# A change to a kernel

A Trainium2 kernel in raw Bass. Each change is traced through the code before it is run; then its result is given, and at the end why.

## The inputs

From the reference program:

~~~python
kernel_name = 'mk_adaln_attn_ffn_d1_seqx_r8_65ba74'
~~~

The reference program's inputs, by name, type and shape:

~~~text
x: float32 [4, 256, 256]
fside_BxSxS_0: float32 [4, 256, 256]
cond_512: float32 [4, 64]
L0_cond_w: float32 [256]
L0_cond_u: float32 [256]
L0_attn_Wq: float32 [256, 2048]
L0_attn_Wk: float32 [256, 512]
L0_attn_Wv: float32 [256, 512]
L0_attn_Wg: float32 [2048, 4]
L0_attn_Wd: float32 [512, 4]
L0_attn_Wo: float32 [2048, 256]
L0_cond2_w: float32 [256]
L0_cond2_u: float32 [256]
L0_ffn_gate_weight: float32 [64, 256]
L0_ffn_gate_up_weights: float32 [64, 256, 192]
L0_ffn_down_weights: float32 [64, 96, 256]
~~~

## The kernel

This version passes the check below. Parts that the changes do not touch are left out, as marked.

~~~python
from contextlib import ExitStack
import numpy as np
import concourse.bass as bass
from concourse import mybir
ALU = mybir.AluOpType
ACT = mybir.ActivationFunctionType
AX = mybir.AxisListType
F32 = mybir.dt.float32
F32R = mybir.dt.float32r
U32 = mybir.dt.uint32
I32 = mybir.dt.int32
SP_ENGINE = mybir.EngineType.SP
PE_ENGINE = mybir.EngineType.PE
ACT_ENGINE = mybir.EngineType.Activation
DVE_ENGINE = mybir.EngineType.DVE
P = 128
KIB = 1024
SLAB = 219 * KIB + 512
BIG = float(2.0 ** 100)
FLT_MIN = float(np.finfo(np.float32).tiny)
FLT_BIG = 3.0e38
EXP_CAP = 30.0
SIG_CAP = 88.0
BANK = 512
def adaln_attn_ffn(nc, x_t, side_t, cond, wu_t, wq_l, wk_l, wv_l, wq_t, wv_t, wgd_l, wo_l, gw_t, experts, out):
    _, NB, CC, T = side_t.shape
    C = CC * P
    NT = NB * T
    NTB = NT // P
    TB = T // P
    HD = P
    H = wq_l.shape[2] // HD
    KV = wk_l.shape[2] // HD
    G = H // KV
    NE = gw_t.shape[2]
    EW = experts.shape[2]
    I2 = (EW - C) // CC
    I = I2 // 2
    TD = cond.shape[1]
    TOPK = 8
    SCALE = float(HD) ** -0.5
    NU = NB * KV
    RW = C + 4
    CAP = NT
    HALF = NT // 2
    R = P // 2
    MORE = P
    NMORE = CAP // R - 1
    NROW = 10
    NCOPY = 4
    LOADS = 16
    PER = NE // LOADS
    NOUT = 6
    NPAIR = NT * TOPK
    assert C == 256 and T == 256 and G == 4 and NTB == 8 and TOPK == 8
    assert NE + (NT * TOPK - NE) // R <= NE + MORE and NE % (2 * LOADS) == 0
    bias_d = nc.dram_tensor("bias_rows", [NB, KV, T], F32, kind="Internal").ap()
    empty_d = nc.dram_tensor("empty_rows", [NB, KV, T], F32, kind="Internal").ap()
    slot_d = nc.dram_tensor("slot_rows", [NE * CAP, RW], F32, kind="Internal").ap()
    pair_d = nc.dram_tensor("pair_rows", [NPAIR, C], F32, kind="Internal").ap()
    with ExitStack() as ctx:
        slab_base = [0]
        slab = ctx.enter_context(nc.sbuf_tensor("slab", [P, SLAB // 4], F32))
        base = nc.sbuf_base - SLAB
        def at(name, shape, off, dt=F32):
            return nc.alloc_sbuf_tensor_at(name, shape, dt, offset=base + off)
        def sem(name):
            return ctx.enter_context(nc.semaphore(name))
        ps = ctx.enter_context(nc.psum_tensor("ps", [P, 8, BANK], F32))
        o = 0
        def take(n):
            nonlocal o
            r = o
            o += n
            return r
# ... lines 76 to 81 left out
        def tiny(name, shape):
            n = int(np.prod(shape[1:])) * 4
            t = at(name, shape, so[0])
            so[0] += (n + 31) // 32 * 32
            assert so[0] <= small + 2 * KIB + 256
            return t
# ... lines 88 to 181 left out
        before = at("before", [P, 3, NE], row_off)
# ... lines 183 to 231 left out
        cond_in = sem("cond_in")
        cond_exp = sem("cond_exp")
        cond_uv = sem("cond_uv")
        cond_scan = sem("cond_scan")
        cond_sum = sem("cond_sum")
        h_full, h_hi, h_lo = sem("h_full"), sem("h_hi"), sem("h_lo")
        proj_done, proj_hi, proj_lo = sem("proj_done"), sem("proj_hi"), sem("proj_lo")
        gate_exp = sem("gate_exp")
        bias_ready = sem("bias_ready")
        empty_ready = sem("empty_ready")
        rows_stored = sem("rows_stored")
        bm_loaded = [sem("bm_loaded0"), sem("bm_loaded1")]
        em_loaded = [sem("em_loaded0"), sem("em_loaded1")]
        bm_ready = sem("bm_ready")
        scores, logits, exps, recips, norms = (sem(n) for n in ("scores", "logits", "exps", "recips", "norms"))
        pt_done, pt_copied = sem("pt_done"), sem("pt_copied")
        ot_done, ot_copied = sem("ot_done"), sem("ot_copied")
        out_done, x_added = sem("out_done"), sem("x_added")
        zeroed = sem("zeroed")
        sig2_ready, h2_full = sem("sig2_ready"), sem("h2_full")
        rt_logits, rt_shift, rt_exp, rt_pick, rt_comb = (
            sem(n) for n in ("rt_logits", "rt_shift", "rt_exp", "rt_pick", "rt_comb"))
        tri_zero, consts_ready, pad_set, ids_set = sem("tri_zero"), sem("consts_ready"), sem("pad_set"), sem("ids_set")
        h2_turned, x2_turned, rows_x, x2_copied = (sem(n) for n in ("h2_turned", "x2_turned", "rows_x", "x2_copied"))
        pos_done, rows_w, counted, cols_ready, cols_turned, rows_ready = (
            sem(n) for n in ("pos_done", "rows_w", "counted", "cols_ready", "cols_turned", "rows_ready"))
        sent = [sem("sent0"), sem("sent1")]
        last_sent = [sem(f"last_sent{j}") for j in range(TOPK)]
        cols_read = sem("cols_read")
        key_made = sem("key_made")
        wts_ld = [sem(f"wts_ld{i}") for i in range(LOADS)]
        rows_ld = [sem(f"rows_ld{i}") for i in range(NROW)]
        gu_copied, dn_copied = sem("gu_copied"), sem("dn_copied")
        xt_done, xt_copied, gu_done, silu_done, act_ready, at_done, at_copied, dn_done, out_copied, dest_ready = (
            sem(n) for n in ("xt_done", "xt_copied", "gu_done", "silu_done", "act_ready", "at_done", "at_copied", "dn_done",
                             "out_copied", "dest_ready"))
        scattered = [sem(f"scattered{i}") for i in range(NOUT)]
        pe_folded, y_copied = sem("pe_folded"), sem("y_copied")
        summed, y_ready, stored = sem("summed"), sem("y_ready"), sem("stored")
        def round_projs(u):
            b, n = divmod(u, KV)
            r = [("Q", u + 2, i) for i in range(2)] if u + 2 < NU else []
            if b + 1 < NB:
                r += ([("G", b + 1, 0), ("V", b + 1, 0)], [("B", b + 1, 0), ("V", b + 1, 1)], [("K", b + 1, 0)], [("K", b + 1, 1)])[n]
            return r
        first_projs = [("G", 0, 0), ("K", 0, 0), ("K", 0, 1), ("B", 0, 0), ("Q", 0, 0), ("Q", 0, 1),
                       ("V", 0, 0), ("V", 0, 1), ("Q", 1, 0), ("Q", 1, 1)]
        order = {}
        for j in first_projs + [j for u in range(NU) for j in round_projs(u)]:
            order[j] = len(order)
        jobs = [(0, 0), (0, 1), (0, 2), (1, 0), (0, 3), (1, 1), (1, 2), (1, 3)]
        job_no = {j: i for i, j in enumerate(jobs)}
        PARTS = 5
        round_jobs = [(c, b, part) for c, b in jobs[2:] for part in range(PARTS)]
        def round_parts(u):
            return round_jobs[2 * u:2 * u + 1], round_jobs[2 * u + 1:2 * u + 2]
        routed_from = (4, 9, 12)
        block_round = (6, 7, 11, 12, 13, 14)
        def routed(u, step):
            return [b for b, r in enumerate(routed_from) if r + step == u]
        QUICK = NB - 2
        quick_block = lambda t: t // TB == QUICK
        def routed_quick(u, step):
            return [b for b in routed(u, step) if b == QUICK]
        def routed_slow(u, step):
            return [b for b in routed(u, step) if b != QUICK]
        def sent_in(u):
            return [t for t, r in enumerate(block_round) if r == u]
        turned_bank = (5, 6, 4)
        turn_bank = lambda t: 4 if t == NTB - 1 else 3
        sent_ahead = lambda t: 16 * TOPK * (t // 2)
        LAST = (NTB - 2, NTB - 1)
        row_buf = lambda t: 2 if t == NTB - 1 else t % 2
        last_bank = (2, 5)
        HELD = NE - TOPK
        FIXED, EXTRA = NE // 2, MORE // 2
        SEQ = list(range(HELD // 2)) + list(range(FIXED, FIXED + EXTRA)) + list(range(HELD // 2, FIXED))
        NDBL = len(SEQ)
        pair_ld = [[wts_ld[2 * r + h] for h in range(2)] for r in range(TOPK)]
        wts_landing = 16 * (PER // 2)
        pair_landing = wts_landing + 16
        GROUPS = [[d] for d in range(TOPK // 2)] + [[d, d + 1] for d in range(TOPK // 2, NDBL, 2)]
        NG = len(GROUPS)
        group_of = {d: g for g, ds in enumerate(GROUPS) for d in ds}
        FIRST_EXTRA = SEQ.index(FIXED)
        LAST_EXTRA = FIRST_EXTRA + EXTRA - 1
        ROUNDS = [[g] for g in range(TOPK // 2)] + [[g, g + 1] for g in range(TOPK // 2, NG, 2)]
        NR = len(ROUNDS)
        TABLE_AT = 5
        IDLE = (5, 2, 3, 2)
        AHEAD = 8
        late_two = free_scored + 7
        def two_kept(i):
            return wts[:, 2 * i * EW:2 * (i + 1) * EW].rearrange("p (e n) -> p e n", e=2)
        def two_experts(i):
            return experts[2 * i:2 * i + 2].rearrange("e p n -> p e n")
        def out_rows(d):
            return eout_first[:, d] if d < 3 else eout[:, d % NOUT]
        block = ctx.enter_context(nc.Block())
        HB = NTB // 2
        @block.sync
        def _(sp):
            by_batch = lambda a, b: a[:, :, b * T:(b + 1) * T]
            sp.dma_start(by_batch(vT, 0), side_t[:, 0]).then_inc(ld_side[0], 16)
            sp.dma_start(wu[:], wu_t).then_inc(ld_wu, 16)
            sp.dma_start(cond_b[:], cond.rearrange("(o b) d -> o (b d)", o=1).to_broadcast([P, NB * TD])).then_inc(ld_cond, 16)
            sp.dma_start(wgd_sb[:], wgd_l).then_inc(ld_wgd, 16)
            for i in range(KV):
                sp.dma_start(wT[:, i * G:(i + 1) * G], wq_t[:, i * G:(i + 1) * G]).then_inc(ld_wtq[i], 16)
            sp.dma_start(wvT[:], wv_t).then_inc(ld_wvt, 16)
            sp.dma_start(xT[:], x_t).then_inc(ld_x, 16)
            sp.dma_start(wq_raw[:], wq_l).then_inc(ld_wq, 16)
            sp.dma_start(wk[:], wk_l).then_inc(ld_wk, 16)
            sp.dma_start(wv[:], wv_l).then_inc(ld_wv, 16)
            sp.dma_start(by_batch(vT, 1), side_t[:, 1]).then_inc(ld_side[1], 16)
            for b in range(2, NB):
                sp.dma_start(by_batch(vT, b), side_t[:, b]).then_inc(ld_side[b], 16)
            sp.dma_start(gwT[:], gw_t).then_inc(ld_gw, 16)
            sp.dma_start(wo_sb[:], wo_l).then_inc(ld_wo, 16)
            for b in range(NB):
                sp.wait_ge(proj_hi, order[("B", b, 0)] + 1)
                sp.dma_start(bias_d[b].rearrange("n (t p) -> (n t) p", p=P), brow[:]).then_inc(rows_stored, 16)
                sp.wait_ge(empty_ready, b + 1)
                sp.dma_start(empty_d[b].rearrange("n (t p) -> (n t) p", p=P), erow[:]).then_inc(rows_stored, 16)
                sp.wait_ge(rows_stored, 32 * (b + 1))
                if b >= 2:
                    sp.wait_ge(logits, 3 * KV * (b - 1))
                    sp.wait_ge(ot_done, 2 * KV * (b - 1))
                else:
                    sp.wait_ge(gate_mix, 1)
                row = lambda d, n: d[b:b + 1, :, 0:n].to_broadcast([P, KV, n])
                sp.dma_start(bm1[b % 2][:], row(bias_d, T)).then_inc(bm_loaded[b % 2], 16)
                sp.dma_start(bm0[b % 2][:], row(bias_d, P)).then_inc(bm_loaded[b % 2], 16)
                if b < 2:
                    sp.wait_ge(wq_lo, KV - 1 + b)
                sp.dma_start(emp[b % 2][:].bitcast(F32), row(empty_d, P)).then_inc(em_loaded[b % 2], 16)
                if b == 0:
                    sp.wait_ge(zeroed, 1)
                    first_rows = slot_d.rearrange("(e r) c -> r e c", e=NE)[0:R]
                    sp.dma_start(first_rows, zero[0:R].unsqueeze(1).to_broadcast([R, NE, RW])).then_inc(zeroed, 16)
            def load_two(i):
                sp.dma_start(two_kept(i), two_experts(i)).then_inc(wts_ld[2 * i // PER], 16)
            def load_rows(d, first):
                if d >= NROW:
                    sp.wait_ge(dest_ready, group_of[d - NROW] + 1)
                for h in range(2):
                    sp.dma_start(xrow[d % NROW][h * R:(h + 1) * R], slot_d[first[h], :]).then_inc(rows_ld[d % NROW], 16)
            sp.wait_ge(proj_done, len(order))
            for i in range(free_projected):
                load_two(i)
            sp.wait_ge(scores, 3 * NU)
            for i in range(free_projected, free_scored):
                load_two(i)
            sp.wait_ge(h2_full, NB)
            sp.wait_ge(out_done, NB + TB)
            for i in range(free_scored, late_two):
                load_two(i)
            for i in range(2):
                sp.wait_ge(sent[i], sent_ahead(LAST[i]))
            base_of = {}
            for d in range(NDBL):
                if d < TOPK // 2:
                    sp.wait_ge(last_sent[2 * d], 16 * len(LAST))
                    sp.wait_ge(last_sent[2 * d + 1], 16 * len(LAST))
                if d == 3:
                    sp.wait_ge(x2_turned, NTB // 2)
                j = SEQ[d]
                if j < FIXED:
                    load_rows(d, [slice((2 * j + h) * CAP, (2 * j + h) * CAP + R) for h in range(2)])
                else:
                    m = j - FIXED
                    if m == 0:
                        sp.wait_ge(rows_ready, 1)
                    if m % AHEAD == 0:
                        _, r16 = nc.values_load_multi_w_load_instructions(
                            t_rows[0:1, 2 * m:2 * (m + AHEAD)], engines=[SP_ENGINE], min_val=0, max_val=NE * CAP - R,
                            skip_runtime_bounds_check_because="each is 0 or an expert's base plus at most its row count less one tile")
                        for k in range(AHEAD):
                            base_of[m + k] = r16[2 * k:2 * k + 2]
                    load_rows(d, [bass.ds(r, R) for r in base_of[m]])
            sp.wait_ge(dn_done, group_of[LAST_EXTRA] + 1)
            for r in range(TOPK):
                last = NDBL - TOPK // 2 + r // 2
                if r % 2 == 0:
                    for i in range(NOUT) if r == 0 else [last % NOUT]:
                        sp.wait_ge(scattered[i], 16 * len(range(i, last + 1, NOUT)))
                k = TOPK - 1 - r
                for h in range(2):
# ... lines 420 to 430 left out
        def _(pool):
# ... lines 432 to 437 left out
            def f32(a):
                return a.bitcast(F32)
            def cond_products(job):
                n = job_no[job]
                b = job[1]
                pool.wait_ge(cond_exp, n + 1)
                nc.gpsimd.tensor_tensor(eukv[:], euk[:], vT[:, :, b * T:(b + 1) * T], ALU.mult).then_inc(cond_uv, 1)
            def cond_sums(job):
                n = job_no[job]
                pool.wait_ge(cond_scan, n + 1)
                pool.wait_ge(cond_uv, n + 1)
                nc.gpsimd.tensor_tensor(df[:], df[:], euk[:], ALU.add).then_inc(cond_sum, 1)
                nc.gpsimd.tensor_tensor(nf[:], nf[:], eukv[:], ALU.add).then_inc(cond_sum, 1)
            def masks(b):
                pool.wait_ge(bm_loaded[b % 2], 32 * (b // 2 + 1))
                for m in (bm0[b % 2][:], bm1[b % 2][:, :, P:T]):
                    nc.gpsimd.affine_select(out=m, in_=m, compare_op=ALU.is_ge, fill=BIG, base=0,
                                            pattern=[[0, KV], [-1, P]], channel_multiplier=1).then_inc(bm_ready, 1)
            def number_rows(t):
                r = rows[t % 2]
                if sent_ahead(t):
                    pool.wait_ge(sent[t % 2], sent_ahead(t))
                nc.gpsimd.iota(r[:, :, C + 1], pattern=[[NT, TOPK]], base=t, channel_multiplier=NTB,
                               allow_small_or_imprecise_dtypes=True).then_inc(ids_set, 1)
                pool.wait_ge(ids_set, t + 1)
                pool.wait_ge(rows_x, t + 1)
# ... lines 464 to 473 left out
            def send_rows(t, picks):
                r = rows[t % 2]
                for k in picks:
                    pool.wait_ge(rows_w, t * TOPK + k + 1)
                    nc.gpsimd.indirect_dma_start(
                        out=slot_d, out_offset=bass.IndirectOffsetOnAxis(ap=pair_slot[:, t, k:k + 1], axis=0),
                        in_=r[:, k, :], in_offset=None).then_inc(sent[t % 2], 16)
            def wq_low(n):
                pool.wait_ge(wq_hi, n + 1)
                w = slice(n * G * HD, (n + 1) * G * HD)
                nc.gpsimd.tensor_tensor(wql[:, :, w], wq_raw[:, :, w], f32(wqh[:, :, w]), ALU.subtract).then_inc(wq_lo, 1)
# ... lines 485 to 497 left out
            for u in range(NU):
                b, n = divmod(u, KV)
                for slot in round_parts(u):
                    for c, jb, part in slot:
                        if part == 0:
                            cond_products((c, jb))
                        if part == 2:
# ... lines 505 to 508 left out
                            cond_sums((c, jb))
                if n == 1 and b + 1 < NB:
                    masks(b + 1)
                if u == KV:
# ... lines 513 to 556 left out
        def _(act):
            seq = [0]
            def link(ins):
                seq[0] += 1
                ins.then_inc(act_seq, 1)
                act.wait_ge(act_seq, seq[0])
# ... lines 563 to 592 left out
            def cond_exps(job):
                act.wait_ge(cond_in, job_no[job] + 1)
                nc.scalar.activation(ek[:], ek[:], ACT.Exp)
                nc.scalar.activation(euk[:], euk[:], ACT.Exp).then_inc(cond_exp, 1)
            def h_hi_part(b):
                act.wait_ge(h_full, b + 1)
                copy(hh[:, b % 2], hf[:, b % 2]).then_inc(h_hi, 1)
            def normalise(u):
                act.wait_ge(recips, u + 1)
                for lg, c in ((lg0, 0), (lg1, G)):
                    for h in range(G):
                        t = lg[u % 2][:, h, :]
                        ins = copy(t, t, rinv[:, u % 2, c + h:c + h + 1])
                    ins.then_inc(norms, 1)
# ... lines 607 to 616 left out
            def load_table(func, i):
                nc.scalar.activation(scrap[:, i:i + 1], tf[:, 0:1], func)
            def route_sig(b):
                act.wait_ge(x_added, b + 1)
                act.wait_ge(cond_uv, job_no[(1, b)] + 1)
                act.wait_ge(cond_scan, job_no[(1, b)] + 1)
                s_ = slice(b * T, (b + 1) * T)
                nc.scalar.activation(vT[:, :, s_], xT[:, :, s_], ACT.Sigmoid).then_inc(sig2_ready, 1)
            def sig_block(i):
                act.wait_ge(x_added, NB + i)
                act.wait_ge(cond_uv, job_no[(1, NB - 1)] + 1)
                act.wait_ge(cond_scan, job_no[(1, NB - 1)] + 1)
                s_ = slice(LAST[i] * P, (LAST[i] + 1) * P)
                nc.scalar.activation(vT[:, :, s_], xT[:, :, s_], ACT.Sigmoid).then_inc(sig2_ready, 1)
            def route_exp(b):
                act.wait_ge(rt_shift, b + (TB if b == NB - 1 else 1))
                nc.scalar.activation(rl[:], rl[:], ACT.Exp).then_inc(rt_exp, 1)
            def fill_rows(t):
                act.wait_ge(pad_set, 2)
                act.wait_ge(h2_turned, t + 1)
                if t == LAST[1]:
                    act.wait_ge(pt_done, 3 * NU)
                elif sent_ahead(t):
                    act.wait_ge(sent[t % 2], sent_ahead(t))
                copy(rows[row_buf(t)][:, :, 0:C], ps[:, turn_bank(t), 0:C].unsqueeze(1).to_broadcast([P, TOPK, C])).then_inc(rows_x, 1)
# ... lines 642 to 652 left out
            def wq_high(n):
                act.wait_ge(ld_wq, 16)
                w = slice(n * G * HD, (n + 1) * G * HD)
                copy(wqh[:, :, w], wq_raw[:, :, w]).then_inc(wq_hi, 1)
# ... lines 657 to 676 left out
            for u in range(NU):
# ... lines 678 to 690 left out
                for c, jb, part in early:
                    if part == 0:
                        cond_exps((c, jb))
                    if part == 4 and c == 0:
                        h_hi_part(jb)
                for b in routed(u, 0):
# ... lines 697 to 720 left out
                for c, jb, part in late:
                    if part == 0:
                        cond_exps((c, jb))
                    if part == 4 and c == 0:
                        h_hi_part(jb)
            load_table(ACT.Sigmoid, 0)
# ... lines 727 to 733 left out
            def copy_turned(a):
                n = len(GROUPS[a])
                act.wait_ge(at_done, a + 1)
                if a >= 2:
                    act.wait_ge(dn_done, a - 1)
                copy(aT[a % 2][0:I, 0:n, :], ps[0:I, 4 + a % 2, 0:n * P].rearrange("p (k t) -> p k t", k=n)).then_inc(at_copied, 1)
            def silu(u):
                n = len(GROUPS[u])
                act.wait_ge(gu_done, u + 1)
                if u >= 1:
                    act.wait_ge(act_ready, u)
                nc.scalar.activation(sact[:, 0:n, :], ps[:, 2 + u % 2, 0:n * I2].rearrange("p (k i) -> p k i", k=n)[:, :, 0:I],
                                     ACT.Silu).then_inc(silu_done, 1)
            def copy_out(a):
                d, n = GROUPS[a][0], len(GROUPS[a])
                act.wait_ge(dn_done, a + 1)
                act.wait_ge(dest_ready, a + 1)
                for x in GROUPS[a]:
                    if x >= NOUT:
# ... lines 753 to 758 left out
            def load_two(i):
                if i == free_kept:
                    act.wait_ge(rows_ready, 1)
                nc.scalar.dma_start(two_kept(i), two_experts(i)).then_inc(wts_ld[2 * i // PER], 16)
# ... lines 763 to 786 left out
            next_two = late_two
            for g in range(NR + 2):
                us = ROUNDS[g - 1] if 1 <= g <= NR else []
                outs = ROUNDS[g - 2] if g >= 2 else []
                if g == 3:
                    act.wait_ge(rows_ld[3], 32)
# ... lines 793 to 795 left out
                for a in outs:
                    copy_turned(a)
                for u in us:
                    silu(u)
                for a in outs:
                    copy_out(a)
                for u in us:
                    copy_down(u)
                if g > 2:
                    for i in range(next_two, min(next_two + len(outs), FIXED)):
                        load_two(i)
                        next_two += 1
# ... lines 808 to 811 left out
        def _(dve):
            seq = [0]
            def link(ins):
                seq[0] += 1
                ins.then_inc(dve_seq, 1)
                dve.wait_ge(dve_seq, seq[0])
            V = nc.vector
# ... lines 819 to 854 left out
            def rev(a):
                return a[:, ::-1]
            def scan_back(c, b, cc):
                dd = decay[:, c, cc, b:b + 1].to_broadcast([P, T])
                V.tensor_tensor_scan(out=rev(nb_[:, cc, 0:T]), data0=dd, data1=rev(ekv[:, cc, :]), initial=0.0, op0=ALU.mult, op1=ALU.add)
                return V.tensor_tensor_scan(out=rev(db_[:, cc, 0:T]), data0=dd, data1=rev(ek[:, cc, :]), initial=0.0, op0=ALU.mult, op1=ALU.add)
            def join_scans(c, b, scanned):
                link(scanned)
                for cc in range(CC):
                    dd = decay[:, c, cc, b:b + 1]
                    V.scalar_tensor_tensor(out=nf[:, cc, :], in0=nb_[:, cc, 1:T + 1], scalar=dd, in1=nf[:, cc, :], op0=ALU.mult, op1=ALU.add)
                    ins = V.scalar_tensor_tensor(out=df[:, cc, :], in0=db_[:, cc, 1:T + 1], scalar=dd, in1=df[:, cc, :], op0=ALU.mult, op1=ALU.add)
                ins.then_inc(cond_scan, 1)
            def h_lo_part(b):
                dve.wait_ge(h_hi, b + 1)
                V.tensor_tensor(hl[:, b % 2], hf[:, b % 2], f32(hh[:, b % 2]), ALU.subtract).then_inc(h_lo, 1)
# ... lines 871 to 919 left out
            def row_sums(u):
                dve.wait_ge(exps, 3 * u + 3)
                link(V.scalar_tensor_tensor(out=rsum[:, u % 2, 0:G], in0=mneg[:, u % 2, 0:G], scalar=float(T - P) / BIG,
                                            in1=rsum[:, u % 2, 0:G], op0=ALU.mult, op1=ALU.add))
                V.reciprocal(rinv[:, u % 2, :], rsum[:, u % 2, :]).then_inc(recips, 1)
            wide = lambda a: a.unsqueeze(2).to_broadcast([P, TB, NE])
            route_ps = ps[:, 2, 0:TB * NE].rearrange("p (t e) -> p t e", t=TB)
            def route_h(b):
                dve.wait_ge(sig2_ready, b + 1)
                s_ = slice(b * T, (b + 1) * T)
                V.tensor_tensor(vT[:, :, s_], vT[:, :, s_], sig[:, :, s_], ALU.mult).then_inc(h2_full, 1)
            def route_shift(b):
                dve.wait_ge(rt_logits, b + 1)
                link(V.tensor_reduce(rmx[:], route_ps, AX.X, ALU.max))
                V.tensor_tensor(rl[:], route_ps, wide(rmx[:]), ALU.subtract).then_inc(rt_shift, 1)
# ... lines 935 to 952 left out
            def route_key(b):
                dve.wait_ge(pos_done, b + 1)
                V.scalar_tensor_tensor(out=key[:], in0=route_ps, scalar=1.0, in1=e_base[:].unsqueeze(1).to_broadcast([P, TB, NE]),
                                       op0=ALU.add, op1=ALU.add).then_inc(key_made, 1)
                dve.wait_ge(key_made, b + 1)
                link(V.tensor_tensor(key[:], key[:], picked[:], ALU.mult))
            def route_slots(b):
                for t in range(TB):
                    ins = V.max(ktop[:, TB * b + t, :], key[:, t, :])
                link(ins)
                hs = slice(TB * b, TB * (b + 1))
                link(V.tensor_scalar(pair_slot[:, hs], ktop[:, hs], -1.0, None, ALU.add))
# ... lines 965 to 1019 left out
            for u in range(NU):
# ... lines 1021 to 1060 left out
                if u == NU - 1:
                    dve.wait_ge(out_done, NB)
                    xs = xT[:, :, b * T:(b + 1) * T]
                    link(V.tensor_tensor(xs, ps[:, 7, :].rearrange("p (m t) -> p m t", m=CC), xs, ALU.add))
                elif n == KV - 1:
                    dve.wait_ge(out_done, b + 1)
                    xs = xT[:, :, b * T:(b + 1) * T]
                    V.tensor_tensor(xs, ps[:, 7, :].rearrange("p (m t) -> p m t", m=CC), xs, ALU.add).then_inc(x_added, 1)
                if u == 0:
                    h_lo_part(1)
                for c, jb, part in early + late:
                    if part == 4 and c == 0:
                        h_lo_part(jb)
                if u + 2 < NU:
# ... lines 1075 to 1085 left out
            def add_block(i):
                dve.wait_ge(out_done, NB + i + 1)
                xs = xT[:, :, last_cols(i)]
                V.tensor_tensor(xs, ps[:, i, 0:CC * P].rearrange("p (m t) -> p m t", m=CC), xs, ALU.add).then_inc(x_added, 1)
            def h2_block(i):
                dve.wait_ge(sig2_ready, NB + i)
                s_ = last_cols(i)
                V.tensor_tensor(vT[:, :, s_], vT[:, :, s_], sig[:, :, s_], ALU.mult).then_inc(h2_full, 1)
            def shift_block(i):
                dve.wait_ge(rt_logits, NB + i)
                link(V.tensor_reduce(rmx[:, i:i + 1], last_ps(i), AX.X, ALU.max))
                V.tensor_scalar(rl[:, i, :], last_ps(i), rmx[:, i:i + 1], None, ALU.subtract).then_inc(rt_shift, 1)
            def slots_block(i):
                dve.wait_ge(pos_done, NB + i)
                V.scalar_tensor_tensor(out=key[:, i, :], in0=last_ps(i), scalar=1.0, in1=e_base[:], op0=ALU.add,
                                       op1=ALU.add).then_inc(key_made, 1)
                dve.wait_ge(key_made, NB + i)
                link(V.tensor_tensor(key[:, i, :], key[:, i, :], picked[:, i, :], ALU.mult))
                link(V.max(ktop[:, LAST[i], :], key[:, i, :]))
                link(V.tensor_scalar(pair_slot[:, LAST[i], :], ktop[:, LAST[i], :], -1.0, None, ALU.add))
            def last_hit(m):
                j, i = divmod(m, len(LAST))
                k, n = TOPK - 1 - j, LAST[i]
                if m >= TOPK:
                    dve.wait_ge(rows_w, TOPK * LAST[0] + m - TOPK + 1)
                V.scalar_tensor_tensor(out=hit[:, m % TOPK, :], in0=key[:, i, :], scalar=ktop[:, n, k:k + 1], in1=rcomb[:, i, :],
                                       op0=ALU.is_equal, op1=ALU.mult, accum_out=rows[row_buf(n)][:, k, C:C + 1]).then_inc(rows_w, 1)
# ... lines 1113 to 1121 left out
            slots_block(0)
            last_hit(0)
            slots_block(1)
            dve.wait_ge(pt_done, 3 * NU)
            dve.wait_ge(pad_set, 3)
            for m in range(1, TOPK * len(LAST)):
                last_hit(m)
            link(V.tensor_scalar(upper[:], iota_p[:], float(R), float(R), ALU.is_ge, ALU.mult))
            link(V.tensor_tensor(row_in[:], iota_p[:], upper[:], ALU.subtract))
            link(V.tensor_scalar(row_back[:], row_in[:], -1.0, float(R - 1), ALU.mult, ALU.add))
            dve.wait_ge(counted, 1)
            cnt = ps[:, 0, 0:NE]
            flat = lambda a: a.rearrange("p e i -> p (e i)")
            part = lambda h: slice(h * R, (h + 1) * R)
            for h in range(2):
                ins = V.tensor_scalar(valid[part(h), 0:FIXED], ps[part(h), 0, h:NE:2], row_in[part(h), 0:1], None, ALU.is_gt)
            link(ins)
            link(V.tensor_scalar(to_dump[:, 0:FIXED], valid[:, 0:FIXED], 1.0, dump_p[:, 0:1], ALU.is_lt, ALU.mult))
            V.tensor_tensor(t_left[:], cnt.unsqueeze(2).to_broadcast([P, NE, NMORE]),
                            i_off[:].unsqueeze(1).to_broadcast([P, NE, NMORE]), ALU.subtract).then_inc(cols_read, 1)
            dve.wait_ge(cols_read, 1)
            def tile_table(step):
                if step == 0:
                    V.tensor_scalar(t_num[:], t_left[:], float(R), None, ALU.min)
                    link(V.tensor_scalar(t_has[:], t_left[:], 0.0, None, ALU.is_gt))
                elif step == 1:
                    V.tensor_tensor_scan(out=flat(t_left[:]), data0=ones[:, 0:1].to_broadcast([P, NE * NMORE]), data1=flat(t_has[:]),
                                         initial=0.0, op0=ALU.mult, op1=ALU.add)
                    link(V.tensor_tensor(ei_row[:], t_num[:], ei_row[:], ALU.add))
                    link(V.tensor_tensor(t_left[:], t_left[:], t_has[:], ALU.mult))
                elif step < 5:
                    of = (ei_row, t_num, ei_off)[step - 2]
                    link(V.scalar_tensor_tensor(out=flat(t_has[:]), in0=flat(t_left[:]), scalar=tile_no[:, 0:1], in1=flat(of[:]),
                                                op0=ALU.is_equal, op1=ALU.mult, accum_out=t_cols[:, step - 2:step - 1]))
                    if step == 4:
                        V.tensor_copy(t_has[:, 0, 0:1], t_cols[:, 0:1]).then_inc(cols_ready, 1)
                else:
                    dve.wait_ge(cols_turned, 1)
                    V.tensor_copy(t_off[:], ps[:, 5, 2 * P:3 * P].rearrange("p (m h) -> p h m", h=2))
                    V.tensor_copy(t_rows[:], ps[:, 5, 0:P]).then_inc(rows_ready, 1)
                    for h in range(2):
                        ins = V.tensor_scalar(valid[part(h), FIXED:FIXED + EXTRA], ps[part(h), 5, P + h:2 * P:2], row_back[part(h), 0:1],
                                              None, ALU.is_gt)
                    link(ins)
                    V.tensor_scalar(to_dump[:, FIXED:FIXED + EXTRA], valid[:, FIXED:FIXED + EXTRA], 1.0, dump_p[:, 0:1], ALU.is_lt,
                                    ALU.mult).then_inc(cols_read, 1)
            def copy_turned_rows(g):
                n = len(GROUPS[g])
                dve.wait_ge(xt_done, g + 1)
                if g >= len(xg):
                    dve.wait_ge(gu_done, g - len(xg) + 1)
                V.tensor_copy(xg[g % len(xg)][:, 0:n].rearrange("p k a t -> p (k a t)"), ps[:, g % 2, 0:n * C]).then_inc(xt_copied, 1)
            def find_rows(g):
                if GROUPS[g][0] == FIRST_EXTRA:
                    dve.wait_ge(cols_read, 2)
                for d in GROUPS[g]:
                    j = SEQ[d]
                    V.tensor_copy(wcol[:, d:d + 1], xrow[d % NROW][:, C:C + 1])
                    ins = V.scalar_tensor_tensor(out=dest[:, d:d + 1], in0=xrow[d % NROW][:, C + 1:C + 2], scalar=valid[:, j:j + 1],
                                                 in1=to_dump[:, j:j + 1], op0=ALU.mult, op1=ALU.add)
                ins.then_inc(dest_ready, 1)
            def weigh(u):
                dve.wait_ge(silu_done, u + 1)
                if u >= 2:
                    dve.wait_ge(at_done, u - 1)
                for k, d in enumerate(GROUPS[u]):
                    ins = V.scalar_tensor_tensor(out=aact[u % 2][:, k, :], in0=sact[:, k, :], scalar=wcol[:, d:d + 1],
                                                 in1=ps[:, 2 + u % 2, k * I2 + I:(k + 1) * I2], op0=ALU.mult, op1=ALU.mult)
                ins.then_inc(act_ready, 1)
            gu_off = {}
            def copy_gate_up(g):
                for d in GROUPS[g]:
                    m = SEQ[d] - FIXED
                    if m < 0:
                        continue
                    if m == 0:
                        dve.wait_ge(rows_ready, 1)
                        for i in range(LOADS):
                            dve.wait_ge(wts_ld[i], wts_landing)
                    if m % AHEAD == 0:
                        _, o8 = nc.values_load_multi_w_load_instructions(
                            t_off[0:1, 1, m:m + AHEAD], engines=[DVE_ENGINE], min_val=0, max_val=(NE - 1) * EW,
                            skip_runtime_bounds_check_because="each is 0 or an expert's number times the width of its weights")
                        for k in range(AHEAD):
                            gu_off[m + k] = o8[k]
                    if m >= NCOPY:
                        dve.wait_ge(gu_done, group_of[FIRST_EXTRA + m - NCOPY] + 1)
                    V.tensor_copy(copy_gu[m % NCOPY][:], wts[:, bass.ds(gu_off[m], CC * I2)]).then_inc(gu_copied, 1)
            for g in range(NR + 1):
                ins_ = ROUNDS[g] if g < NR else []
                for x in ins_:
                    copy_turned_rows(x)
                    find_rows(x)
                us = ROUNDS[g - 1] if g else []
                for k in range(max(len(us), len(ins_))):
                    if k < len(us):
                        dve.wait_ge(dest_ready, us[k] + 1)
                        weigh(us[k])
                    if k < len(ins_):
                        copy_gate_up(ins_[k])
                if g == TABLE_AT:
                    tile_table(5)
                if g == 0:
                    tile_table(0)
                    tile_table(1)
                elif g == 1:
                    tile_table(2)
                    tile_table(3)
                elif g == 2:
                    tile_table(4)
            for r in range(TOPK):
                dve.wait_ge(pair_ld[r][0], pair_landing)
                ins = V.tensor_tensor(x2tm[:, 0:HB], x2tm[:, 0:HB], pairs[r][:, 0:HB], ALU.add)
                if r + 1 < TOPK:
                    link(ins)
            ins.then_inc(y_ready, 1)
        @block.tensor
        def _(pe):
            def mm3(o_, a, b_, start, stop):
                nc.tensor.matmul(o_, a[0], b_[0], start=start, stop=False)
                nc.tensor.matmul(o_, a[0], b_[1], start=False, stop=False)
                return nc.tensor.matmul(o_, a[1], b_[0], start=False, stop=stop)
            T_ = lambda o_, i_, n=P: nc.tensor.transpose(o_, i_, ident[0:n, 0:n])
            pe.wait_ge(ld_wgd, 16)
            for m in range(H):
                if m % G == 0:
                    pe.wait_ge(ld_wtq[m // G], 16)
                nc.tensor.matmul(ps[0:KV, 7, 0:C], wgd_sb[:, m, :], wT[:, m, :], start=(m == 0), stop=(m == H - 1))
            pe.wait_ge(ld_wvt, 16)
            for m in range(KV):
                ins = nc.tensor.matmul(ps[0:KV, 7, C:2 * C], wgd_sb[:, H + m, :], wvT[:, m, :], start=(m == 0), stop=(m == KV - 1))
            ins.then_inc(gate_mix, 1)
            pe.wait_ge(ident_ready, 2)
            pe.wait_ge(gmix_out, 1)
            for j in range(2 * CC):
                ins = T_(ps[:, 6, j * KV:(j + 1) * KV], gmix[:, j // CC, j % CC * P:(j % CC + 1) * P], KV)
            ins.then_inc(gmix_turned, 1)
            def proj(j):
                kind, i, h = j
                k = order[j]
                b = i // KV if kind == "Q" else i
                p = ps[:, k % 2, :]
                if k == 0:
                    pe.wait_ge(gate_mix_out, 1)
                if k >= 2:
                    pe.wait_ge(proj_lo, k - 1)
                if kind == "G":
                    pe.wait_ge(h_full, b + 1)
                    for t in range(TB):
                        for cc in range(CC):
                            ins = nc.tensor.matmul(p[:, t * 2 * KV:(t + 1) * 2 * KV], hf[:, b % 2, cc, t * P:(t + 1) * P], wgd[:, cc, :],
                                                   start=(cc == 0), stop=(cc == CC - 1))
                elif kind == "B":
                    pe.wait_ge(bias_ready, b + 1)
                    ins = T_(p[0:8, 0:P], bneg[:].rearrange("p n t -> p (n t)"))
                elif kind == "V":
                    if i == 0:
                        pe.wait_ge(ld_wv, 16)
                    pe.wait_ge(h_full, b + 1)
                    for cc in range(CC):
                        ins = nc.tensor.matmul(p, hf[:, b % 2, cc, h * P:(h + 1) * P], wv[:, cc, :], start=(cc == 0), stop=(cc == CC - 1))
                elif kind == "K":
                    if i == 0:
                        pe.wait_ge(ld_wk, 16)
                    pe.wait_ge(h_full, b + 1)
                    for m in range(2):
                        for cc in range(CC):
                            ins = nc.tensor.matmul(p[:, m * T:(m + 1) * T], wk[:, cc, (2 * h + m) * HD:(2 * h + m + 1) * HD],
                                                   hf[:, b % 2, cc, :], start=(cc == 0), stop=(cc == CC - 1))
                else:
                    pe.wait_ge(h_lo, b + 1)
                    if i < KV:
                        pe.wait_ge(wq_lo, i + 1)
                    for m in range(2):
                        head = (i % KV) * G + 2 * h + m
                        for cc in range(CC):
                            s_ = slice(head * HD, (head + 1) * HD)
                            ins = mm3(p[:, m * T:(m + 1) * T], (wqh[:, cc, s_], wql[:, cc, s_]), (hh[:, b % 2, cc, :], hl[:, b % 2, cc, :]),
                                      cc == 0, cc == CC - 1)
                ins.then_inc(proj_done, 1)
            def make_scores(u):
                b, n = divmod(u, KV)
                pe.wait_ge(proj_lo, order[("K", b, 0) if n == 0 and b else ("Q", u, 1)] + 1)
                for i in range(3):
                    if u:
                        pe.wait_ge(logits, 3 * (u - 1) + i + 1)
# ... lines 1308 to 1312 left out
                    if i == 1:
                        for t in sent_in(u - 2):
                            pe.wait_ge(rows_x, t + 1)
                    if i == 2 and u >= 2:
                        pe.wait_ge(pt_copied, 3 * (u - 2) + 3)
                    heads = range(G) if i == 0 else range(2 * (i - 1), 2 * i)
# ... lines 1319 to 1351 left out
            def project_out(u):
                b, n = divmod(u, KV)
                pe.wait_ge(ot_copied, 2 * u + 2)
                if u == 0:
                    pe.wait_ge(ld_wo, 16)
                if n == 0 and b:
                    pe.wait_ge(x_added, b)
                for m in range(CC):
                    for h in range(G):
                        ins = nc.tensor.matmul(ps[:, 7, m * T:(m + 1) * T], wo_sb[:, n * G + h, m * P:(m + 1) * P], oT[:, h, :],
                                               start=(n == 0 and m == 0 and h == 0),
                                               stop=((n == KV - 1 or u == NU - 2) and m == CC - 1 and h == G - 1))
                if n == KV - 1 or u == NU - 2:
                    ins.then_inc(out_done, 1)
            def project_last(i):
                pe.wait_ge(ot_copied, 2 * (NU - 1) + i + 1)
                pe.wait_ge(proj_lo, len(order))
                for m in range(CC):
                    for h in range(G):
                        ins = nc.tensor.matmul(ps[:, i, m * P:(m + 1) * P], wo_sb[:, (KV - 1) * G + h, m * P:(m + 1) * P],
                                               oT[:, h, i * P:(i + 1) * P], start=(m == 0 and h == 0), stop=(m == CC - 1 and h == G - 1))
                ins.then_inc(out_done, 1)
            def logits_block(i):
                pe.wait_ge(h2_full, NB + i)
                pe.wait_ge(key_made, NB - 1)
                pe.wait_ge(logits, 3 * NU)
                for cc in range(CC):
                    ins = nc.tensor.matmul(ps[:, last_bank[i], 0:NE], vT[:, cc, LAST[i] * P:(LAST[i] + 1) * P], gwT[:, cc, :],
                                           start=(cc == 0), stop=(cc == CC - 1))
                ins.then_inc(rt_logits, 1)
            def positions_block(i):
                pe.wait_ge(rt_shift, NB + i)
                pe.wait_ge(rt_pick, LAST[i] + 1)
                o_ = ps[:, last_bank[i], 0:NE]
                nc.tensor.matmul(o_, tri[:], picked[:, i, :], start=True, stop=False)
                nc.tensor.matmul(o_, ones[:], before[:, LAST[i] % 3, :], start=False, stop=True).then_inc(pos_done, 1)
# ... lines 1388 to 1408 left out
            def turn_block(t, u):
                pe.wait_ge(logits, 3 * min(u + 1, NU - 1) + turn_bank(t) - 1)
                if t:
                    pe.wait_ge(rows_x, t if turn_bank(t) == 3 else t - 1)
                for cc in range(CC):
                    ins = T_(ps[:, turn_bank(t), cc * P:(cc + 1) * P], vT[:, cc, t * P:(t + 1) * P])
                ins.then_inc(h2_turned, 1)
# ... lines 1416 to 1421 left out
            for u in range(NU):
# ... lines 1423 to 1439 left out
                for j in projs[nq:]:
                    proj(j)
                if n == 2 and u != NU - 2:
                    project_out(u)
                if u + 2 < NU:
                    make_scores(u + 2)
                if n != 2 and u != NU - 1:
                    project_out(u)
                for c in routed_quick(u + 1, 2):
                    route_positions(c, u + 1)
            def turn_tokens(src, k, done):
                for t in range(2):
                    for cc in range(CC):
                        ins = T_(ps[:, 6 + k % 2, (t * CC + cc) * P:(t * CC + cc + 1) * P],
                                 src[:, cc, (2 * k + t) * P:(2 * k + t + 1) * P])
                ins.then_inc(done, 1)
# ... lines 1456 to 1459 left out
                turn_block(t, NU - 1)
            for i in range(TB):
                positions_block(i)
            nc.tensor.matmul(ps[:, 0, 0:NE], ones[:], before[:, NTB % 3, :], start=True, stop=True).then_inc(counted, 1)
            for k in range(4):
                if k >= 2:
                    pe.wait_ge(x2_copied, k - 1)
                turn_tokens(xT, k, x2_turned)
            pe.wait_ge(cols_read, 1)
            pe.wait_ge(x2_copied, NTB // 2)
            off_of = {}
            def turn_rows(g):
                if g >= 2:
                    pe.wait_ge(xt_copied, g - 1)
                for k, d in enumerate(GROUPS[g]):
                    pe.wait_ge(rows_ld[d % NROW], 32 * (d // NROW + 1))
                    for cc in range(CC):
                        ins = T_(ps[:, g % 2, (k * CC + cc) * P:(k * CC + cc + 1) * P], xrow[d % NROW][:, cc * P:(cc + 1) * P])
                ins.then_inc(xt_done, 1)
            def turn_act(a):
                pe.wait_ge(act_ready, a + 1)
                if a >= 2:
                    pe.wait_ge(at_copied, a - 1)
                if a == TABLE_AT:
                    pe.wait_ge(cols_read, 2)
                for k in range(len(GROUPS[a])):
                    ins = T_(ps[0:I, 4 + a % 2, k * P:(k + 1) * P], aact[a % 2][:, k, :])
                ins.then_inc(at_done, 1)
            def gate_up(u):
                for d in GROUPS[u]:
                    m = SEQ[d] - FIXED
                    if m == 0:
                        pe.wait_ge(rows_ready, 1)
                        for i in range(LOADS):
                            pe.wait_ge(wts_ld[i], wts_landing)
                    if 0 <= m and m % AHEAD == 0:
                        _, o8 = nc.values_load_multi_w_load_instructions(
                            t_off[0:1, 0, m:m + AHEAD], engines=[PE_ENGINE], min_val=0, max_val=(NE - 1) * EW,
                            skip_runtime_bounds_check_because="each is 0 or an expert's number times the width of its weights")
                        for k in range(AHEAD):
                            off_of[m + k] = o8[k]
                pe.wait_ge(xt_copied, u + 1)
                if u >= 2:
                    pe.wait_ge(act_ready, u - 1)
                for k, d in enumerate(GROUPS[u]):
                    j = SEQ[d]
                    if j < FIXED:
                        pe.wait_ge(wts_ld[2 * j // PER], wts_landing)
                    else:
                        m = j - FIXED
                        pe.wait_ge(gu_copied, m + 1)
                    for cc in range(CC):
                        for h in range(2):
                            if j < FIXED:
                                w = (2 * j + h) * EW + cc * I2
                                moving = wts[:, w:w + I2]
                            elif h == 0:
                                moving = wts[:, bass.ds(off_of[m] + cc * I2, I2)]
                            else:
                                moving = copy_gu[m % NCOPY][:, cc * I2:(cc + 1) * I2]
                            ins = nc.tensor.matmul(ps[h * R:(h + 1) * R, 2 + u % 2, k * I2:(k + 1) * I2],
                                                   xg[u % len(xg)][:, k, cc, h * R:(h + 1) * R], moving, start=(cc == 0), stop=(cc == CC - 1))
                ins.then_inc(gu_done, 1)
            def down(a):
                pe.wait_ge(at_copied, a + 1)
                if a >= 2:
                    pe.wait_ge(out_copied, a - 1)
                for k, d in enumerate(GROUPS[a]):
                    j = SEQ[d]
                    if j >= FIXED:
                        m = j - FIXED
                        pe.wait_ge(dn_copied, m + 1)
                    for h in range(2):
                        if j < FIXED:
                            w = (2 * j + h) * EW + CC * I2
                            moving = wts[0:I, w:w + C]
                        elif h == 0:
                            moving = wts[0:I, bass.ds(off_of[m] + CC * I2, C)]
                        else:
                            moving = copy_dn[m % NCOPY][0:I, :]
                        ins = nc.tensor.matmul(ps[h * R:(h + 1) * R, 6 + a % 2, k * C:(k + 1) * C], aT[a % 2][0:I, k, h * R:(h + 1) * R], moving,
                                               start=True, stop=True)
                ins.then_inc(dn_done, 1)
            def keep_clock(n):
                for _ in range(n):
                    nc.tensor.matmul(ps[:, 5, :], ident[:], x2tm[:, 0:2, :].rearrange("p t c -> p (t c)"), start=True, stop=True)
            for g in range(NR + 2):
                outs = ROUNDS[g - 2] if g >= 2 else []
                if g < len(IDLE):
                    keep_clock(IDLE[g])
                for x in ROUNDS[g] if g < NR else []:
                    turn_rows(x)
                for a in outs:
                    turn_act(a)
                for u in ROUNDS[g - 1] if 1 <= g <= NR else []:
                    gate_up(u)
                for a in outs:
                    down(a)
                if g == TABLE_AT:
                    pe.wait_ge(cols_ready, 1)
                    pe.wait_ge(at_copied, g - 1)
                    for k in range(3):
                        ins = T_(ps[:, 5, k * P:(k + 1) * P], t_cols[:, k:k + 1].to_broadcast([P, P]))
                    ins.then_inc(cols_turned, 1)
            for r in range(-1, TOPK):
                if r >= 0:
                    pe.wait_ge(pair_ld[r][1], pair_landing)
                for i in range(2):
                    terms = x2tm if r < 0 else pairs[r]
                    ins = nc.tensor.matmul(ps[:, i, :], ident[:], terms[:, HB + 2 * i:HB + 2 * i + 2].rearrange("p b c -> p (b c)"),
                                           start=(r < 0), stop=(r == TOPK - 1))
                    if r == TOPK - 1:
                        ins.then_inc(pe_folded, 1)
_INS = ['x_t', 'side_t', 'cond_512', 'wu_t', 'wq_l', 'wk_l', 'wv_l', 'wq_t', 'wv_t', 'wgd_l', 'wo_l', 'gw_t', 'experts']
_OUTS = [((4, 256, 256), 'float32')]
def laid_out(np_, inputs):
    by_row = lambda a: np_.ascontiguousarray(np_.reshape(a, (a.shape[0] // P, P, a.shape[1])).transpose(1, 0, 2))
    turned = lambda a: np_.ascontiguousarray(np_.transpose(a, (0, 2, 1)).reshape(a.shape[0], -1, P, a.shape[1]).transpose(2, 0, 1, 3))
    vecs = [inputs["L0_cond_w"], inputs["L0_cond_u"], inputs["L0_cond2_w"], inputs["L0_cond2_u"]]
    return {
        "x_t": by_row(np_.reshape(inputs["x"], (-1, inputs["x"].shape[2])).T),
        "side_t": turned(inputs["fside_BxSxS_0"]),
        "wu_t": np_.ascontiguousarray(np_.stack([np_.reshape(v, (-1, P)) for v in vecs]).reshape(-1, P).T),
        "wq_l": by_row(inputs["L0_attn_Wq"]),
        "wk_l": by_row(inputs["L0_attn_Wk"]),
        "wv_l": by_row(inputs["L0_attn_Wv"]),
        "wq_t": by_row(inputs["L0_attn_Wq"].T),
        "wv_t": by_row(inputs["L0_attn_Wv"].T),
        "wgd_l": by_row(np_.concatenate([inputs["L0_attn_Wg"], inputs["L0_attn_Wd"]])),
        "wo_l": by_row(inputs["L0_attn_Wo"]),
        "gw_t": by_row(inputs["L0_ffn_gate_weight"].T),
    }
def kernel(**inputs):
    import numpy as _np
    import concourse.bacc as _bacc
    from concourse import mybir as _mybir
    from concourse.bass_utils import run_bass_kernel_spmd as _run
    nc = _bacc.Bacc("TRN2", target_bir_lowering=False, num_devices=1, dynamic_dma_scratch_size=4096)
    arrays, args = {}, []
    inputs = dict(inputs, **laid_out(_np, inputs))
    gu, dn = inputs["L0_ffn_gate_up_weights"], inputs["L0_ffn_down_weights"]
    ne, inner, width = dn.shape
    packed = _np.zeros((ne, 128, 2 * gu.shape[2] + width), dn.dtype)
    packed[:, :, :2 * gu.shape[2]] = _np.reshape(gu, (ne, 2, 128, gu.shape[2])).transpose(0, 2, 1, 3).reshape(ne, 128, -1)
    packed[:, :inner, 2 * gu.shape[2]:] = dn
    inputs = dict(inputs, experts=packed)
    for name in _INS:
        a = _np.ascontiguousarray(inputs[name])
        arrays[f"in_{name}_dram"] = a
        args.append(nc.dram_tensor(f"in_{name}_dram", a.shape, _mybir.dt.from_np(a.dtype), kind="ExternalInput").ap())
    for i, (shape, dtype) in enumerate(_OUTS):
        dt = _mybir.dt.from_np(_np.dtype(dtype))
        args.append(nc.dram_tensor(f"out_{i}_dram", shape, dt, kind="ExternalOutput").ap())
    adaln_attn_ffn(nc, *args)
    r = _run(nc, [arrays], core_ids=[0])
    return r.results[0]["out_0_dram"]
~~~

## The check

Each version is built for the chip and then run in the instruction-level simulator with its race detector on. The run must end, and the outputs must be finite and agree with the reference within bounds. A version can fail by a data race, a semaphore race, a deadlock, NaN or inf, wrong values, a read of memory that it has not written, or a refusal by the build. The simulator fills memory that was never written with NaN and refuses most reads of bytes that still belong to an earlier tile.

## Change 1, to the kernel above

~~~diff
--- before.py
+++ after.py
@@ -319,6 +319,7 @@
         NR = len(ROUNDS)
         TABLE_AT = 5
         IDLE = (5, 2, 3, 2)
+        OLD_FIRST = range(1, TOPK // 2 + 1)
         AHEAD = 8
         late_two = free_scored + 7
         def two_kept(i):
@@ -1209,12 +1210,15 @@
                     V.tensor_copy(copy_gu[m % NCOPY][:], wts[:, bass.ds(gu_off[m], CC * I2)]).then_inc(gu_copied, 1)
             for g in range(NR + 1):
                 ins_ = ROUNDS[g] if g < NR else []
+                us = ROUNDS[g - 1] if g else []
+                if g in OLD_FIRST:
+                    for u in us:
+                        weigh(u)
                 for x in ins_:
                     copy_turned_rows(x)
                     find_rows(x)
-                us = ROUNDS[g - 1] if g else []
                 for k in range(max(len(us), len(ins_))):
-                    if k < len(us):
+                    if k < len(us) and g not in OLD_FIRST:
                         dve.wait_ge(dest_ready, us[k] + 1)
                         weigh(us[k])
                     if k < len(ins_):
@@ -1547,7 +1551,8 @@
                 outs = ROUNDS[g - 2] if g >= 2 else []
                 if g < len(IDLE):
                     keep_clock(IDLE[g])
-                for x in ROUNDS[g] if g < NR else []:
+                xs = ROUNDS[g] if g < NR else []
+                for x in xs if g not in OLD_FIRST else []:
                     turn_rows(x)
                 for a in outs:
                     turn_act(a)
@@ -1555,6 +1560,8 @@
                     gate_up(u)
                 for a in outs:
                     down(a)
+                for x in xs if g in OLD_FIRST else []:
+                    turn_rows(x)
                 if g == TABLE_AT:
                     pe.wait_ge(cols_ready, 1)
                     pe.wait_ge(at_copied, g - 1)
~~~

### Trace

1. The hunks, in order.
   - `OLD_FIRST = range(1, TOPK // 2 + 1)` gives 1, 2, 3, 4.
   - DVE loop: in rounds 1 to 4 `weigh` moves ahead of `copy_turned_rows`/`find_rows`. In those rounds `dve.wait_ge(dest_ready, us[k] + 1)` no longer runs. Touched: wcol, sact, aact, banks 2/3, silu_done, at_done, act_ready, dest_ready.
   - PE loop, first part: in rounds 1 to 4 `turn_rows` is skipped at its old place.
   - PE loop, second part: it is issued after `down`. Touched: banks 0/1, xt_done, xt_copied, rows_ld.

2. Round contents. GROUPS begins [0], [1], [2], [3], [4,5], and ROUNDS begins [0], [1], [2], [3], [4,5] as group numbers. So rounds 1 to 4 weigh u = 0, 1, 2, 3, one group each. Round 5 weighs groups 4 and 5 with the old wait.

3. Does the new order deadlock?
   - Round 1: PE `gate_up(0)` needs xt_copied 1, made in DVE round 0. ACT `silu(0)` follows, then `weigh(0)`. PE `turn_rows(1)` then gives xt_done 2 for `copy_turned_rows(1)`.
   - Round 2: `turn_act(0)` needs act_ready 1, already made. ACT runs `copy_turned(0)` and `silu(1)` (gu_done 2, act_ready 1); `weigh(1)` needs silu_done 2. `down(0)` needs at_copied 1. No wait points back at the late `turn_rows(2)`.
   - Round 4: `turn_act(2)` needs act_ready 3, from `weigh(2)` in DVE round 3. `gate_up(3)` needs xt_copied 4, also round 3. `turn_rows(4)` needs xt_copied 3.
   - Round 5: `turn_rows(5)` is back at the front and needs xt_copied 4. The table step needs cols_ready, from `tile_table(4)` in round 2, and at_copied 4.

   The printed waits form no cycle.

4. Do the PSUM banks still hold? `turn_rows(g)` still waits xt_copied g-1 before reusing bank g%2. `keep_clock` writes bank 5 only in rounds 0 to 3. In round 3 it precedes `turn_act(1)` on the PE, and ACT reads bank 5 only after at_done 2. Banks 2/3 stay guarded by `pe.wait_ge(act_ready, u - 1)`. Nothing is lost here.

5. What did the removed wait order? `find_rows(g)` writes `wcol[:, d:d + 1]` by `V.tensor_copy`, which carries no increment; the later `dest` op increments dest_ready. `weigh(u)` reads `scalar=wcol[:, d:d + 1]`. Both run on DVE. The Trainium skill's VectorE page states that a same-engine read-after-write is not made safe by the DRAIN, and that a [P,1] scalar operand can be read stale without a semaphore. Something must therefore replace dest_ready.

6. Does silu_done replace it? `weigh(u)` waits silu_done u+1, from `silu(u)` after gu_done u+1, from `gate_up(u)` after xt_copied u+1. That increment sits on `copy_turned_rows(u)`, issued before `find_rows(u)`. The chain thus ends before the wcol write and does not cover it.

7. Does another DVE wait fall between?
   - u=0: round 0 ends in `tile_table(0)` and `tile_table(1)`, whose `link` waits for later DVE ops. Completion of those covers the earlier wcol write, on the pattern of t_num, unlinked before a linked t_has. Closed.
   - u=1: round 1 ends in `tile_table(2)` and `tile_table(3)`, both linked. Closed.
   - u=2: round 2 ends in `tile_table(4)`, which has a linked op. Closed.
   - u=3: round 3 runs `weigh(2)`, `copy_turned_rows(3)`, `find_rows(3)`. `copy_gate_up(3)` hits `continue` because m < 0. There is no tile_table in round 3, and TABLE_AT is 5. Round 4 then begins with `weigh(3)`, with only silu_done 4 and at_done 2 in front.

8. Can u=3 be ordered through ACT or PE? at_done 2 comes from `turn_act(1)` after act_ready 2, which is older. `silu(3)` waits gu_done 4 and act_ready 3; the latter is `weigh(2)`, older than `find_rows(3)`. ACT `copy_out(1)` in round 3 waits dest_ready 2 only, and `copy_out(2)` comes after `silu(3)`. SP's dest_ready waits feed loads of d >= 10, which `gate_up(3)` does not need. ACT lines 793 to 795 and parts of copy_out and copy_down are left out; nothing printed carries dest_ready 4 to DVE before `weigh(3)`.

9. Practical timing: the `dest` op lies between write and read, and a long wait follows, so the value would probably be right. The pair wcol[:, 3] write and wcol[:, 3] read remains without a semaphore order, which the race detector looks for.

10. Weighing: no deadlock, bank conflict or build refusal was found. The forecast is a data race on wcol column 3 between `find_rows(3)` and `weigh(3)` in round 4. The remaining doubt is an unseen wait on ACT.

Verdict before the run: it fails with a data race (chance of passing: 14 in 100).

### Result

The version failed with a data race.

~~~text
RaceCondition: Single-core race (core 0)
READ(wcol_161) without proper synchronization with prior op WRITE(wcol_161) which is DVE instruction #728, but this READ is only synchronized with DVE instructions through #727.
Prior Instruction I-5294 : DVE TensorCopy out=[dt.float32@wcol_161_set+3:[[96, 128], [1, 1]]] in=[dt.float32@xrow3_175_set+256:[[260, 128], [1, 1]]] 
Current Instruction I-5298 : DVE TensorScalarPtr wait:S[at_done]>=2 out=[dt.float32@aact1_171_set:[[192, 128], [1, 96]]] in=[dt.float32@sact_162_set:[[192, 128], [1, 96]], dt.float32@wcol_161_set+3:[[96, 128], [1, 1]], dt.float32@ps_set+1632:[[4096, 128], [1, 96]]] op0=AluOpType.mult reverse0=False op1=AluOpType.mult reverse1=False apply_transpose=False is_tensor_scalar_addr=False is_scalar_tensor_tensor=True is_tensor_tensor_scan=False negate_second_output=False  update:S[act_ready]++1
~~~

## Trying a fix

Step 7 found this fault: DVE #728 (I-5294) is `find_rows(3)`'s write of wcol column 3; I-5298 is `weigh(3)`, synchronized only through #727. The change's new early loop needs `dest_ready` at u + 1; one wait there serves all four rounds.

~~~diff
--- before.py
+++ after.py
@@ -1214,4 +1214,5 @@
                 if g in OLD_FIRST:
                     for u in us:
+                        dve.wait_ge(dest_ready, u + 1)
                         weigh(u)
                 for x in ins_:
~~~

The `dest` op follows the `wcol` copy on the in-order DVE, and its increment is the signal that the passing kernel used for this read. `find_rows(u)` is issued one round before `weigh(u)`, so the count u + 1 is reachable and no cycle arises. No space or increment count changes. The late `turn_rows` on PE keeps its waits on `rows_ld` and `xt_copied`. A race hidden behind the first one remains possible but looks unlikely. Chance of passing: 91 in 100.

The patched version passed the check.

The run confirms that the added wait clears the reported race with the moved order kept; the patched version was not run on a chip. The patch cures the fault and takes back no line of the change. In rounds 1 to 3 the wait repeats order that the linked `tile_table` ops already give; only round 4 lacked it.

## Why change 1 failed

The message reports a same-engine read-after-write that no semaphore orders, and the Trainium skill's VectorE page states that the DRAIN alone does not make such a read safe. Before the change, `dve.wait_ge(dest_ready, us[k] + 1)` stood ahead of each `weigh` and gave that order, because the `dest` op that raises it is issued after the copy into `wcol`.

That page also measured that one intervening DVE op removes the stale read, and the `dest` op stands between. A chip would likely read correctly here (not run).

The trace in hindsight. Step 7 decided it, with step 6: columns 0 to 2 are covered by linked table steps, and column 3 by nothing.

One false statement: step 3, "Round 5: `turn_rows(5)` is back at the front and needs xt_copied 4". `ROUNDS[4]` is `[4, 5]`, so `turn_rows(5)` runs late in round 4; the front of round 5 runs `turn_rows(6)` and `turn_rows(7)`, needing `xt_copied` 5 and 6. The verdict does not rest on it.

Step 8 left ACT lines unseen; the message settles that none of them carried `dest_ready` 4 to DVE ahead of the read. The patched version's pass agrees with step 3's finding of no cycle, since it keeps the new order.

To carry over. When a consumer is moved ahead on its own engine and its wait goes, follow the remaining waits back, signal by signal, to the compute ops or drains on the writing engine that they rest on, and check, for every trip separately, that at least one of these ops is the write being read or an op issued after it on that engine.
